# A change to a kernel

A Trainium2 kernel in raw Bass. Each change is traced through the code before it is run; then its result is given, and at the end why.

## The inputs

From the reference program:

~~~python
kernel_name = 'mk_adj_preln_d2_adj_r2_287347'
_drawn_inputs = setup_inputs
def setup_inputs(seed: int=0):
    np.random.seed(seed)
    _w = jnp.asarray
    def _rec_inputs():
        import jax
        import jax.numpy as jnp
        _gk = jax.random.key(seed)
        x = -0.0005207 + 1.001 * jax.random.normal(jax.random.fold_in(_gk, 1), (4096, 128), jnp.float32)
        _w = (1.0 + jnp.arange(4096, dtype=jnp.float32)) ** (-0.5)
        _w = _w / _w.mean()
        _pij = jnp.clip(0.000488281 * _w[:, None] * _w[None, :], 0.0, 1.0)
        _a = jax.random.uniform(jax.random.fold_in(_gk, 2), (4096, 4096)) < _pij
        _af = _a.astype(jnp.float32)
        adj = _af
        return (x, adj)
    x, adj = _rec_inputs()
    def _L0_gnn_setup():
        import jax, jax.numpy as jnp
        import numpy as np
        NEG_INF = -9000000000000000.0
        NEG_SLOPE = 0.2
        key = jax.random.key(seed)
        k1, k2, k3, k4 = jax.random.split(key, 4)
        N, d_in, d_out = (4096, 128, 128)
        x = jax.random.normal(k1, (N, d_in), dtype=jnp.float32)
        adj = jax.random.randint(k2, (N, N), 0, 2).astype(jnp.float32)
        W = jax.random.normal(k3, (d_in, d_out), dtype=jnp.float32) * (1.0 / np.sqrt(d_in))
        a = jax.random.normal(k4, (2 * d_out,), dtype=jnp.float32) * (1.0 / np.sqrt(2 * d_out))
        return {'x': x, 'adj': adj, 'W': W, 'a': a}
    _L0_gnn_all = _L0_gnn_setup()
    _L0_gnn_in = {k: v for k, v in _L0_gnn_all.items() if k in ('W', 'a')}
    del _L0_gnn_all
    def _L1_gnn_setup():
        import jax, jax.numpy as jnp
        import numpy as np
        N = 4096
        D = 128
        CUTOFF = 1.0
        MU = 1.0
        SIGMA = 0.5
        def sensitivity(r, mu, sigma):
            return jnp.exp(-(1.0 / r - 1.0 / mu) ** 2 / (2.0 * sigma * sigma))
        key = jax.random.key(seed)
        k_z, k_d, k_w = jax.random.split(key, 3)
        z = jax.random.normal(k_z, (N, D), dtype=jnp.float32)
        dist_matrix = jax.random.uniform(k_d, (N, N), dtype=jnp.float32) * 2.0 + 0.05
        W = jax.random.normal(k_w, (D, D), dtype=jnp.float32)
        B = jnp.zeros((D,), dtype=jnp.float32)
        return {'z': z, 'dist_matrix': dist_matrix, 'W': W, 'B': B}
    _L1_gnn_all = _L1_gnn_setup()
    _L1_gnn_in = {k: v for k, v in _L1_gnn_all.items() if k in ('W', 'B')}
    del _L1_gnn_all
    return {'x': x, 'adj': adj, 'L0_gnn_W': _L0_gnn_in['W'], 'L0_gnn_a': _L0_gnn_in['a'], 'L1_gnn_W': _L1_gnn_in['W'], 'L1_gnn_B': _L1_gnn_in['B']}
def setup_inputs(seed=0):
    import zlib
    import numpy as np
    out = dict(_drawn_inputs(seed))
    spreads = {'L1_gnn_B': (0.0, 0.1)}
    factors = {}
    for name, (base, spread) in spreads.items():
        noise = np.random.default_rng([zlib.crc32(name.encode()), seed]).standard_normal(out[name].shape)
        drawn = base * np.exp(spread * noise) if base else spread * noise
        out[name] = jnp.asarray(drawn.astype(out[name].dtype))
    for name, factor in factors.items():
        out[name] = (out[name] * factor).astype(out[name].dtype)
    return out
~~~

## The kernel

This version passes the check below. Parts that the changes do not touch are left out, as marked.

~~~python
import concourse.bass as bass
from concourse import mybir
from contextlib import ExitStack
REDUCE_MAX = bass.bass_isa.ReduceOp.max
N, D, P = 4096, 128, 128
NB = N // P
SG = 4
HR = N // SG
KB = HR // P
CC = 4
CW = N // CC
HK = 4
CHUNKS = SG * CC * 2
# ... lines 14 to 16 left out
QA, AA, ONE, WH, SS, DD, TW = 0, 1, 2, 3, 131, 132, 133
# ... lines 18 to 24 left out
TINY = 1.0e-30
EPS = 1e-5
SLOPE = 0.2
RANGE = 20.0
MASKED = -3.0e38
BELOW_ONE = 1.0 - 2.0 ** -24
EDGE = 4096.0
TAKEN = -1.0
SKIPPED = 8192.0
GE = 8
RING_GROUPS = 4
LANES = 16
# ... lines 37 to 43 stand in the diff
    for i in range(1, n):
        at = int((low + (high - low) * i / n) ** 2) // 8 * 8
        if all(abs(at - b) >= 16 for b in bounds):
            bounds.add(at)
    bounds = sorted(bounds)
    return [(lo // BW, lo % BW, lo % BW + hi - lo) for lo, hi in zip(bounds, bounds[1:])]
SEGMENTS = [segments(n) for n in (21, 14, 11, 10)]
def chunk(i):
    s = i // (2 * CC)
    first = 1 if s == 0 else s
    return s, (first + i % (2 * CC) // 2) % CC, i % 2
def is_diagonal(i):
    s, c, _ = chunk(i)
    return s == c
def column_step(s):
    return next(n for n in range(CC * s, CC * s + CC) if chunk(2 * n)[1] == 0)
PIECES = [((0, 1, 2, 3), 32, 16, 32), ((4, 5, 6, 7), 24, 16, 16), ((8, 9, 10, 11), 24, 8, 32),
          ((12, 13, 14), 16, 8, 16), ((15,), 8, 0, 16)]
SUPER_OF_PIECE = [steps[0] // CC for steps, _, _, _ in PIECES]
# ... lines 63 to 76 left out
MAX_LANE = max(LANE_SLOTS)
MAX_SLOTS = max(slots for _, slots, _, _ in PIECES)
MERGE_COL, SHARED_COL = 64, 192
def half_at(t):
    return t % 2 * (KB // 2) + t // 2
def piece_segments(n):
    s = SUPER_OF_PIECE[n]
    columns = {chunk(2 * step)[1] for step in PIECES[n][0]}
    return [x for x in SEGMENTS[s] if x[0] // 2 in columns]
NCAND = max(len(piece_segments(n)) for n in range(len(PIECES))) * 8
DVE_CHECKED = [0, 1, 2, 4, 6, 10, 11, 14, 18, 20, 23, 27]
ACT_CHECKED = [i for i in range(CHUNKS) if i not in DVE_CHECKED]
# ... lines 89 to 94 stand in the diff
DECODE_SHARED_AT = {10: 0, 18: 1, 26: 2}
QUAD_SCORES_AT, PAIR_SCORES_AT = 2, 4
HUB_ORDER = [2, 3, 4, 5, 6, 7, 0, 1]
HUB_AT = {6: [0], 7: [1], 9: [2, 3], 10: [4], 11: [5, 6], 12: [7]}
# ... lines 99 to 108 stand in the diff
EPILOGUE_AT = {20: 0, 28: 1}
OWN_WEIGHTS_AT = {8: 0, 17: 1, 25: 2, CHUNKS: 3}
ADD_OWN_AT = {13: 0, 21: 1, 30: 2}
def gnn_program(nc, x, adj, w0, a0, w1, b1, out):
    fp32, bf16, fp8, i32, u32 = (mybir.dt.float32, mybir.dt.bfloat16, mybir.dt.float8e4, mybir.dt.int32,
                                 mybir.dt.uint32)
    ALU, ACT, AX = mybir.AluOpType, mybir.ActivationFunctionType, mybir.AxisListType
    adj_chunks = adj.rearrange("(s h k p) (c n) -> s c h p k n", s=SG, h=2, k=HK, p=P, n=CW)
    adj_tiles = adj.rearrange("(s p k) n -> s k p n", p=P, k=KB)
    x_octants = x.rearrange("(s p h k) d -> s h p k d", s=SG, p=P, h=2, k=HK)
    out_supers = out.rearrange("(s p k) d -> s p k d", s=SG, p=P, k=KB)
    out_tiles = out.rearrange("(s p k) d -> s k p d", p=P, k=KB)
# ... lines 121 to 123 left out
    with ctx:
        def sb(name, shape, dt=fp32):
            return ctx.enter_context(nc.sbuf_tensor(name, shape, dt))
        def sem(name):
            return ctx.enter_context(nc.semaphore(name))
        ring = sb("adj_ring", [P, AR, HK * CW])
# ... lines 130 to 133 left out
        whe = sb("whe", [P, NB, TW])
# ... lines 135 to 144 left out
        trash_a = sb("trash_a", [P, HK * CW], fp8)
# ... lines 146 to 194 left out
        r_quad = sb("r_quad", [P, 2, KB * 32])
        r_pair = sb("r_pair", [P, 2, HK * 32])
        shared_slots = sb("shared_slots", [32, 32])
        shared_i = sb("shared_i", [P, KB], i32)
        shared_empty = sb("shared_empty", [P, KB], i32)
        shared_lane = sb("shared_lane", [P, KB], i32)
        shared_column = sb("shared_column", [P, KB], i32)
        shared_index = sb("shared_index", [P, 2, KB], i32)
        shared_on = sb("shared_on", [P, 2, KB, KB, HK])
        edge_w = sb("edge_w", [P, GE, KB])
        full = sb("full", [P, len(PIECES), 3])
        bad_v = sb("bad_v", [P, NVC])
# ... lines 207 to 213 stand in the diff
        ends_all = sb("ends_all", [P, 4])
# ... lines 215 to 221 stand in the diff
        top_s = sb("top_s", [P, 1])
        top_l = sb("top_l", [P, 1])
        neg_top = sb("neg_top", [P, 1])
        den = sb("den", [P, 1])
        ring_hi = ring[:, :, :].bitcast(bf16).rearrange("p r (n two) -> p r n two", two=2)[:, :, :, 1]
        bits = bits_i[:, :, :, :].bitcast(fp32)
        w0T = hub_w[:, 0, 0, :]
        s_by_bit = hub_w[:, 1, :, :].rearrange("p b i -> p (b i)")[:, 0:NB * KB]
        hub_rows = hub_w[:, 0, :, :].rearrange("p b i -> p (b i)")[:, 0:E1]
        trash_v = summed[:, :, :].bitcast(fp8).rearrange("p k n -> p (k n)")[:, 0:HK * CW]
        general_mem = spread[:, :, :, :].rearrange("p b e l -> p (b e l)")
        ones, w1_sb, b1_sb, x1_tile, h2, h2T = (general_mem[:, n * D:(n + 1) * D] for n in range(6))
# ... lines 234 to 250 left out
        def diagonal_of(i):
            slot = ring[:, i % AR, :]
            return bass.AP(slot.tensor, slot.offset + i % 2 * HK * P, [list(slot.ap[0]), [CW + P, HK], [1, P]])
        bank = [ctx.enter_context(nc.psum_tensor(f"bank{n}", [P, 512], fp32)) for n in range(8)]
# ... lines 255 to 260 left out
        w_loaded, a_loaded, hub_whe_loaded = sem("w_loaded"), sem("a_loaded"), sem("hub_whe_loaded")
        x_loaded = [sem(f"x_loaded{o}") for o in range(XO)]
        adj_ready = [sem(f"adj_ready{c}") for c in range(AR)]
        small_set, ident_set, mask_step, masks_set, code_set, tail_set = (
            sem(n) for n in ("small_set", "ident_set", "mask_step", "masks_set", "code_set", "tail_set"))
        w0T_done, w0T_copied, wa_done, wa_copied = (
            sem(n) for n in ("w0T_done", "w0T_copied", "wa_done", "wa_copied"))
        stats_set, moments_set, std_set, rstd_set, shift_set, hn_done, hT_done, hT_copied = (
            sem(n) for n in ("stats_set", "moments_set", "std_set", "rstd_set", "shift_set", "hn_done", "hT_done", "hT_copied"))
        whe_done, whe_copied = sem("whe_done"), sem("whe_copied")
        ends_step, ends_reduced, dmax_set, end_max_set, a_set, qa_set, sd_set, pair_done, self_set = (
            sem(n) for n in ("ends_step", "ends_reduced", "dmax_set", "end_max_set", "a_set", "qa_set", "sd_set",
                             "pair_done", "self_set"))
        s_by_bit_set, s_slots_done, r_slots_set, r_rows_done, r_rows_set = (
            sem(n) for n in ("s_by_bit_set", "s_slots_done", "r_slots_set", "r_rows_done", "r_rows_set"))
        checked_v, signed, checked_a, diag_cleared, diag_clean, packed, scanned = (
            sem(n) for n in ("checked_v", "signed", "checked_a", "diag_cleared", "diag_clean", "packed", "scanned"))
        hub_turned, hub_kept, r_hub_set, hub_scaled, hub_w_set, hub_added, hub_rows_set, hub_spread = (
            sem(n) for n in ("hub_turned", "hub_kept", "r_hub_set", "hub_scaled", "hub_w_set", "hub_added", "hub_rows_set",
                             "hub_spread"))
        col_turned, col_scaled, hub_square_clear, col_w_set, col_added = (
            sem(n) for n in ("col_turned", "col_scaled", "hub_square_clear", "col_w_set", "col_added"))
        picked, removed, full_seen, placed_set, words_done, decode_step, index_set, bits_set, table_stored = (
            sem(n) for n in ("picked", "removed", "full_seen", "placed_set", "words_done", "decode_step", "index_set", "bits_set",
                             "table_stored"))
        gathered = [sem(f"gathered{g}") for g in range(RING_GROUPS)]
        last_gathered = [sem(f"last_gathered{e}") for e in range(LAST_TURNS)]
        part_weighed, part_masked = sem("part_weighed"), sem("part_masked")
        weight_step, spread_set, scattered, acc_read, epilogue_step, stored = (
            sem(n) for n in ("weight_step", "spread_set", "scattered", "acc_read", "epilogue_step",
                             "stored"))
        part_spread, part_scattered, part_inverse, part_finished, own_w_set, own_added = (
            sem(n) for n in ("part_spread", "part_scattered", "part_inverse", "part_finished", "own_w_set", "own_added"))
        shared_set, s_by_quad_set, quads_done, r_quad_set, merged, shared_cand_set, shared_picked, shared_removed = (
            sem(n) for n in ("shared_set", "s_by_quad_set", "quads_done", "r_quad_set", "merged", "shared_cand_set",
                             "shared_picked", "shared_removed"))
# ... lines 297 to 303 stand in the diff
            sem(n) for n in ("g0_vec", "g0_exp", "g0_tr", "g0_ev", "g0_mm", "g0_std", "g0_h2tr",
                             "g0_h2T", "g0_msg"))
        g1_loaded, g1_vec, g1_act, g1_tr, g1_ev, g1_mm, g1_row_free = (
            sem(n) for n in ("g1_loaded", "g1_vec", "g1_act", "g1_tr", "g1_ev", "g1_mm", "g1_row_free"))
        def gathered_upto(g):
            return 16 * sum(ROWS_OF_GROUP[m] for m in range(g % RING_GROUPS, g + 1, RING_GROUPS))
        block = ctx.enter_context(nc.Block())
        @block.sync
        def _(sp):
            def load_chunk(i):
                s, c, h = chunk(i)
                sp.dma_start(ring[:, i % AR, :].rearrange("p (k n) -> p k n", k=HK),
# ... lines 316 to 323 left out
            for i in range(AR, CHUNKS):
# ... lines 325 to 330 left out
                if old in DVE_CHECKED:
                    sp.wait_ge(checked_v, DVE_CHECKED.index(old) + 1)
                else:
                    sp.wait_ge(checked_a, ACT_CHECKED.index(old) + 1)
# ... lines 335 to 341 left out
            sp.wait_ge(flag_set, 1)
            general = sp.value_load(flag[0:1, 0:1])
# ... lines 344 to 376 left out
        def _(pool):
# ... lines 378 to 381 left out
            nc.gpsimd.tensor_scalar(offdiag[:, :], ident[:, :], -1.0, 1.0, ALU.mult, ALU.add).then_inc(code_set, 1)
# ... lines 383 to 398 left out
            for b in range(N // BW):
                nc.gpsimd.memset(code_w[64:128, b, :], float(BW * b // 64)).then_inc(code_set, 1)
# ... lines 401 to 405 left out
            nc.gpsimd.memset(whe[:, :, ONE], 1.0).then_inc(tail_set, 1)
# ... lines 407 to 413 left out
            for s in range(SG):
                pool.dma_start(table_supers[s], whe[:, s * KB:(s + 1) * KB, :]).then_inc(table_stored, 16)
            pool.wait_ge(table_stored, 16 * SG)
            pool.dma_start(hub_whe[:, :], table[0:P, :]).then_inc(hub_whe_loaded, 16)
            for g in range(GROUPS):
                n = PIECE_OF_GROUP[g]
                if IS_SHARED[g]:
                    pool.wait_ge(shared_index_set, n + 1)
                elif g == FIRST_GROUP[n]:
                    pool.wait_ge(index_set, n + 1)
                if g < RING_GROUPS:
                    pool.wait_ge(whe_done, 2 * XO)
                else:
                    pool.wait_ge(scattered, g - RING_GROUPS + 1)
                for t in range(ROWS_OF_GROUP[g]):
                    at = (g - FIRST_GROUP[n]) * GE + t
                    row_of = shared_index[:, n % 2, t:t + 1] if IS_SHARED[g] else index[:, n % 3, at:at + 1]
                    pool.indirect_dma_start(
                        out=rows[:, g % RING_GROUPS * GE + t, :], out_offset=None, in_=table,
# ... lines 433 to 438 stand in the diff
            pe.wait_ge(w_loaded, 16)
            nc.tensor.transpose(bank[7][:, 0:D], w0_sb[:, 0:D], ident[:, :]).then_inc(w0T_done, 1)
            pe.wait_ge(w0T_copied, 1)
            pe.wait_ge(a_loaded, 16)
            nc.tensor.matmul(bank[6][:, 0:2], w0T, a_sb[:, :], start=True, stop=True).then_inc(wa_done, 1)
            def transpose_h(n):
                pe.wait_ge(hn_done, n + 1)
                if n >= 2:
                    pe.wait_ge(hT_copied, n - 1)
                for b in range(4):
                    last = nc.tensor.transpose(bank[4 + n % 2][:, b * P:(b + 1) * P],
                                               hn_block(4 * n + b), ident[:, :])
# ... lines 451 to 461 left out
            def turn_hub(i):
# ... lines 463 to 466 left out
                columns = ring_hi[:, i % AR, 0:CW].rearrange("p (m b) -> p b m", b=KB)
# ... lines 468 to 472 left out
            def turn_columns(i):
# ... lines 474 to 485 left out
                for k in range(HK):
                    if s + h + k:
                        last = nc.tensor.matmul(to[:, k * P:(k + 1) * P], ring_hi[:, i % AR, k * CW:k * CW + P],
                                                ident_bf[:, :], start=True, stop=True, skip_group_check=True)
                last.then_inc(col_turned, 1)
            def pack(i):
# ... lines 492 to 498 left out
                if i in CLEANED:
                    pe.wait_ge(diag_clean, CLEANED.index(i) + 1)
                ks = [k for k in range(h * HK, (h + 1) * HK) if s or k]
                for half in range(2):
# ... lines 503 to 508 left out
                    for k in ks:
                        row_at = k % HK * CW + half * BW
                        own = k * P - half * BW
                        if i in CLEANED and 0 <= own < BW:
# ... lines 513 to 528 left out
            def row_scores(s, half):
# ... lines 530 to 542 left out
                for b in range(4):
                    nb = KB * s + 4 * half + b
                    last = nc.tensor.transpose(to[:, b * P:(b + 1) * P], whe[:, nb, SS:SS + 1].broadcast_to([P, P]),
                                               ident[:, :])
                last.then_inc(r_rows_done, 1)
            def hub_group(m):
# ... lines 549 to 551 left out
                for b in range(4):
                    last = nc.tensor.matmul(bank[7][:, 0:E1], hub_w[:, m % 2, b, :],
                                            whe[:, 4 * HUB_ORDER[m] + b, ONE:ONE + E1],
                                            start=(m + b == 0), stop=(m + b == XO + 2))
                last.then_inc(hub_added, 1)
            def place(n):
                to = bank[4] if n == 0 else bank[7]
                if n == 0:
                    pe.wait_ge(hub_kept, 2 * CC)
                elif n == 2:
                    pe.wait_ge(r_rows_set, 2 * SG)
                elif n == 4:
                    pe.wait_ge(shared_on_set, n)
                else:
                    pe.wait_ge(col_w_set, 2 * SUPER_OF_PIECE[n] + 2)
                pe.wait_ge(picked, sum(ROUNDS[:n + 1]))
                pe.wait_ge(shared_set, 7)
                for q in range(HK):
                    at = MERGE_COL + q * REST[n]
                    last = nc.tensor.matmul(to[0:32, at:at + REST[n]], own_lane[:, q, :],
                                            slots[:, LANE_SLOTS[n]:LANE_SLOTS[n] + REST[n]],
                                            start=True, stop=True, skip_group_check=True)
                last.then_inc(merged, 1)
                if LANE_GROUPS[n]:
                    pe.wait_ge(placed_set, n + 1)
                    for g in range(LANE_GROUPS[n]):
                        last = nc.tensor.matmul(to[:, g * GE:(g + 1) * GE], placed[:, g, :], turn_of_p[:, :],
                                                start=True, stop=True, skip_group_check=True)
                    last.then_inc(words_done, 1)
# ... lines 581 to 596 left out
            def add_columns(s):
# ... lines 598 to 607 left out
                for t in range(KB):
                    last = nc.tensor.matmul(acc_of(t), weights[:, t, :], hub_whe[:, ONE:ONE + E1], start=(t % 3 == 0),
                                            stop=True, skip_group_check=True)
                last.then_inc(col_added, 1)
            def add_own(s):
                pe.wait_ge(own_w_set, s + 1)
                for t in range(KB):
                    last = nc.tensor.matmul(acc_of(t), own_w[:, t, :], whe[:, s * KB + t, ONE:ONE + E1], start=False,
                                            stop=True, skip_group_check=True)
                last.then_inc(own_added, 1)
            def scatter_turn(g, t):
                whole = ROWS_OF_GROUP[g] == GE
                turn = t if whole else t // 2
                at = t if whole else half_at(t)
                return nc.tensor.matmul(acc_of(t), spread[:, g % 2, at * KB:(at + 1) * KB, :],
                                        rows[:, g % RING_GROUPS * GE + turn, ONE:ONE + E1], start=False, stop=True,
                                        skip_group_check=True)
            def scatter(g):
                pe.wait_ge(gathered[g % RING_GROUPS], gathered_upto(g))
                pe.wait_ge(spread_set, g + 1)
                for t in range(KB):
                    last = scatter_turn(g, t)
# ... lines 630 to 637 stand in the diff
                pe.wait_ge(part_spread, e + 1)
                for t in (2 * e, 2 * e + 1):
                    last = scatter_turn(GROUPS - 1, t)
                last.then_inc(part_scattered, 1)
            def spread_hub():
                pe.wait_ge(hub_rows_set, 1)
                where = ident[:, :].rearrange("p (m t) -> p t m", t=KB)
                for t in range(KB):
                    last = nc.tensor.matmul(acc_of(t)[0:P // KB, :], where[:, t, :], hub_rows, start=False,
                                            stop=True, skip_group_check=True)
                last.then_inc(hub_spread, 1)
            transpose_h(0)
# ... lines 650 to 659 left out
            for i in range(CHUNKS):
# ... lines 661 to 671 left out
                if i in PLACE_AT:
                    place(PLACE_AT[i])
                for m in HUB_AT.get(i - 1, ()):
                    hub_group(m)
                if i == SPREAD_HUB_AT:
                    spread_hub()
                if i in ADD_COLUMNS_AT:
                    add_columns(ADD_COLUMNS_AT[i])
                if i == PLACE_LATE_AT:
                    place(3)
                if i in ADD_OWN_AT:
                    add_own(ADD_OWN_AT[i])
                if i in SCATTER_AT:
                    scatter(SCATTER_AT[i])
                if i in PLACE_SHARED_AT:
# ... lines 687 to 692 stand in the diff
            add_columns(SG - 1)
            add_own(SG - 1)
            scatter(8)
            scatter(9)
            scatter_last(0)
            scatter_last(1)
            scatter_last(2)
            scatter_last(3)
            count_bad()
            def general_transposes(tr, ev, t):
                for n in range(8):
                    if n >= 4:
# ... lines 705 to 710 left out
            pe.wait_ge(flag_set, 1)
            general = pe.value_load(flag[0:1, 0:1])
            with pe.If(general != 0):
# ... lines 714 to 721 left out
                with pe.Fori(0, NB) as t:
# ... lines 723 to 725 left out
                    for jb in range(NB):
                        last = nc.tensor.matmul(bank[4][:, 0:D], g_wT[:, jb * P:(jb + 1) * P], whe[:, jb, WH:WH + D],
# ... lines 728 to 744 left out
        def _(act):
# ... lines 746 to 767 left out
            def copy_projection(n):
                for half in range(2):
                    act.wait_ge(whe_done, 2 * n + half + 1)
                    nb = 4 * n + 2 * half
                    nc.scalar.activation(whe[:, nb:nb + 2, WH:TW],
                                         bank[6 + half][:, 0:2 * (D + 2)].rearrange("p (b n) -> p b n", b=2),
                                         ACT.Copy).then_inc(whe_copied, 1)
            def keep_hub(i):
                c = chunk(i)[1]
                for half in range(2):
                    act.wait_ge(hub_turned, i + half + 1)
                    nc.scalar.activation(hub_mask[:, KB * c + 4 * half:KB * c + 4 * half + 4, :],
                                         bank[4 + half][:, :].rearrange("p (b i) -> p b i", b=4),
                                         ACT.Copy, saturate=False).then_inc(hub_kept, 1)
            def check(i):
                n = ACT_CHECKED.index(i)
                act.wait_ge(adj_ready[i % AR], (i // AR + 1) * 16)
                if n >= 1:
                    act.wait_ge(checked_a, n)
# ... lines 787 to 792 stand in the diff
                act.wait_ge(r_rows_done, 2 * s + half + 1)
                if s:
                    act.wait_ge(col_scaled, s)
                    act.wait_ge(r_hub_set, 1)
                source = bank[4 + half] if s == 0 else bank[5 + half] if s == 1 else bank[7]
                nc.scalar.activation(r_rows[:, 4 * half:4 * half + 4, :],
                                     source[:, :].rearrange("p (b i) -> p b i", b=4), ACT.Exp,
                                     scale=-(1 - SLOPE)).then_inc(r_rows_set, 1)
            def own_weights(s):
                act.wait_ge(self_set, 1)
                if s:
                    act.wait_ge(own_added, s)
# ... lines 805 to 821 left out
            row_weights(0, 0)
            row_weights(0, 1)
            act.wait_ge(dmax_set, 1)
            nc.scalar.activation(whe[:, :, AA], whe[:, :, DD], ACT.Exp, bias=neg_dmax[:, :]).then_inc(a_set, 1)
            nc.scalar.activation(whe[:, :, QA], whe[:, :, DD], ACT.Exp, scale=SLOPE, bias=neg_dmax[:, :]).then_inc(qa_set, 1)
# ... lines 827 to 831 left out
            for i in range(CHUNKS):
                for s, half in ROW_WEIGHTS_AT.get(i, ()):
                    row_weights(s, half)
# ... lines 835 to 852 left out
                if i in ACT_CHECKED:
                    check(i)
# ... lines 855 to 861 left out
            act.wait_ge(flag_set, 1)
            general = act.value_load(flag[0:1, 0:1])
# ... lines 864 to 885 left out
        def _(dve):
            def mask(ins, n):
                ins.then_inc(mask_step, 1)
                dve.wait_ge(mask_step, n)
            mask(nc.vector.memset(iota[:, 0:1], 0.0), 1)
            for n in range(7):
                w = 1 << n
                mask(nc.vector.tensor_scalar(iota[:, w:2 * w], iota[:, 0:w], float(w), None, ALU.add), 2 + n)
# ... lines 894 to 897 left out
            mask(nc.vector.tensor_tensor(part_of[:, :], part_mod[:, 0:1], quarter_of[:, :], ALU.add), 14)
            nc.vector.tensor_scalar(ident[:, :], iota[:, :], part_of[:, :], None, ALU.is_equal).then_inc(ident_set, 1)
            dve.wait_ge(ident_set, 1)
            nc.vector.tensor_reduce(lane_of_p[:, :], ident[:, :].rearrange("p (l j) -> p l j", j=KB), AX.X,
                                    ALU.add).then_inc(mask_step, 1)
            nc.vector.tensor_reduce(turn_of_p[:, :], ident[:, :].rearrange("p (l j) -> p j l", j=KB), AX.X,
                                    ALU.add).then_inc(mask_step, 1)
            nc.vector.tensor_reduce(bit_of_m[:, :], ident[:, :].rearrange("p (k l) -> p k l", k=KB), AX.X,
                                    ALU.add).then_inc(mask_step, 1)
            nc.vector.tensor_reduce(lane_of_m[:, :], ident[:, :].rearrange("p (k l) -> p l k", k=KB), AX.X,
                                    ALU.add).then_inc(mask_step, 1)
# ... lines 909 to 929 left out
            def check(i):
                n = DVE_CHECKED.index(i)
                dve.wait_ge(adj_ready[i % AR], (i // AR + 1) * 16)
                if n:
                    dve.wait_ge(checked_v, n)
                nc.vector.scalar_tensor_tensor(trash_v, ring[:, i % AR, :], 1.0, ring[:, i % AR, :],
                                               ALU.is_ge, ALU.not_equal,
                                               accum_out=bad_v[:, n:n + 1], saturate=False).then_inc(checked_v, 1)
            def clear_diagonal(i):
                dve.wait_ge(checked_v, DVE_CHECKED.index(i) + 1)
# ... lines 940 to 943 left out
            def clean_diagonal(i):
                dve.wait_ge(adj_ready[i % AR], (i // AR + 1) * 16)
                dve.wait_ge(code_set, 1)
                if i >= 8:
                    dve.wait_ge(packed, i - 7 if i % 2 == 0 else i - 7)
                nc.vector.tensor_tensor(clean[:, i % 2, :, :], diagonal_of(i),
                                        offdiag[:, :].rearrange("p (o n) -> p o n", o=1).broadcast_to([P, HK, P]),
                                        ALU.mult).then_inc(diag_clean, 1)
# ... lines 952 to 963 left out
            def pick(n):
# ... lines 965 to 973 left out
                nc.vector.tensor_reduce(full[:, n, 0:1], cand[:, 0:w].rearrange("p (g e) -> p g e", e=8)[:, :, 7],
                                        AX.X, ALU.max)
# ... lines 976 to 994 left out
            def pick_shared(n):
# ... lines 996 to 1002 left out
                nc.vector.tensor_tensor(shared_cand[:, 0:w].rearrange("p (q r) -> p q r", q=HK),
                                        source[0:32, MERGE_COL:MERGE_COL + w].rearrange("p (q r) -> p q r", q=HK),
                                        iota[0:32, 0:HK].rearrange("p (q o) -> p q o", o=1).broadcast_to([32, HK, REST[n]]),
                                        ALU.add).then_inc(shared_cand_set, 1)
# ... lines 1007 to 1027 left out
            def decode_shared(n):
                w = TURNS[n]
                source = (bank[4] if n == 0 else bank[7])[:, SHARED_COL:SHARED_COL + w]
                def step(ins):
                    ins.then_inc(shared_step, 1)
# ... lines 1033 to 1037 left out
                step(nc.vector.tensor_scalar(shared_empty[:, 0:w], source, HK * EDGE, SKIPPED, ALU.is_lt, ALU.mult))
# ... lines 1039 to 1053 left out
                step(nc.vector.tensor_tensor(
                    lane_is[:, 0:w, :], shared_lane[:, 0:w].rearrange("p (e o) -> p e o", o=1).broadcast_to([P, w, HK]),
                    lane_number[:, :].rearrange("p (o q) -> p o q", o=1).broadcast_to([P, w, HK]), ALU.is_equal))
# ... lines 1057 to 1064 left out
            def decode(n):
# ... lines 1066 to 1072 left out
                nc.vector.tensor_scalar(empty_i[:, 0:w], source[:, 0:w], EDGE, SKIPPED, ALU.is_lt,
# ... lines 1074 to 1166 left out
            def hub(m):
# ... lines 1168 to 1172 left out
                dve.wait_ge(hub_kept, 2 * (next(i for i in range(0, 2 * CC, 2) if chunk(i)[1] == n // 2) // 2) + n % 2 + 1)
                if m >= 2:
                    dve.wait_ge(hub_added, m - 1)
                for b in range(4):
                    nb = 4 * n + b
                    last = nc.vector.tensor_scalar(hub_w[:, m % 2, b, :], r_hub[:, :], whe[:, nb, QA:QA + 1],
                                                   whe[:, nb, AA:AA + 1], ALU.mult, ALU.max)
# ... lines 1180 to 1206 left out
            def epilogue(s):
# ... lines 1208 to 1215 left out
                for n, (lo, hi) in enumerate(LAST_PARTS):
                    dve.wait_ge(epilogue_step, 3 * s + n + 1)
                    for t in range(lo, hi):
                        own = x_sb[:, s * KB + t, :]
                        last = nc.vector.scalar_tensor_tensor(own, acc_of(t)[:, 1:E1], rden[:, t:t + 1], own, ALU.mult,
                                                              ALU.add)
                last.then_inc(acc_read, 1)
            def finish_last(n):
# ... lines 1224 to 1230 left out
                for t in range(lo, hi):
                    own = x_sb[:, (SG - 1) * KB + t, :]
                    last = nc.vector.scalar_tensor_tensor(own, acc_of(t)[:, 1:E1], rden[:, t:t + 1], own, ALU.mult, ALU.add)
                last.then_inc(part_finished, 1)
            def judge_early():
                def verdict(ins, n):
                    ins.then_inc(verdict_step, 1)
                    dve.wait_ge(verdict_step, n)
                dve.wait_ge(checked_v, NVC)
                dve.wait_ge(full_seen, len(PIECES))
                dve.wait_ge(shared_seen, len(PIECES))
                dve.wait_ge(end_max_set, 1)
                nc.vector.tensor_reduce(verdicts[:, 1:2], bad_v[:, :], AX.X, ALU.max).then_inc(verdict_step, 1)
                verdict(nc.vector.tensor_reduce(verdicts[:, 2:3], full[:, :, :].rearrange("p s n -> p (s n)"), AX.X, ALU.max), 2)
                verdict(nc.vector.tensor_scalar(verdicts[:, 1:2], verdicts[:, 1:2], 0.0, None, ALU.is_le), 3)
                verdict(nc.vector.tensor_scalar(verdicts[:, 2:3], verdicts[:, 2:3], EDGE, verdicts[:, 1:2],
# ... lines 1247 to 1265 stand in the diff
            moments(1)
            dve.wait_ge(wa_done, 1)
            nc.vector.tensor_copy(w0_sb[:, D:D + 2], bank[6][:, 0:2]).then_inc(wa_copied, 1)
            moments(2)
            for o in range(XO):
                deviation_inverse(o)
                if o + MOMENTS_AHEAD < XO:
                    moments(o + MOMENTS_AHEAD)
            for i in range(2):
                check(i)
            nc.vector.tensor_reduce(kq_of_m[:, :, :], ident[:, :].rearrange("p (k q c) -> p k c q", k=KB, q=HK), AX.X,
                                    ALU.add).then_inc(shared_set, 1)
            nc.vector.tensor_reduce(quad_of_m[:, :], lane_of_m[:, :].rearrange("p (q c) -> p q c", q=HK), AX.X,
                                    ALU.add).then_inc(mask_step, 1)
            nc.vector.tensor_reduce(quad_of_e[:, :], ident[:, :].rearrange("p (q j) -> p q j", q=HK), AX.X,
                                    ALU.add).then_inc(shared_set, 1)
            nc.vector.tensor_reduce(hq_of_e[:, :], ident[:, :].rearrange("p (x j) -> p x j", x=2 * HK), AX.X,
                                    ALU.add).then_inc(mask_step, 1)
            nc.vector.tensor_reduce(quad_of_tq[:, :], ident[0:32, 0:32].rearrange("p (t q) -> p q t", q=HK), AX.X,
                                    ALU.add).then_inc(mask_step, 1)
            nc.vector.tensor_reduce(turn_of_tq[:, :], ident[0:32, 0:32].rearrange("p (t q) -> p t q", q=HK), AX.X,
                                    ALU.add).then_inc(shared_set, 1)
            nc.vector.tensor_reduce(pair_of_tq[:, :], ident[0:32, 0:32].rearrange("p (u x) -> p x u", u=HK), AX.X,
                                    ALU.add).then_inc(mask_step, 1)
            nc.vector.tensor_reduce(half_of_tq[:, :], ident[0:32, 0:32].rearrange("p (u x) -> p u x", u=HK), AX.X,
                                    ALU.add).then_inc(shared_set, 1)
            nc.vector.tensor_scalar(own_lane[:, :, :].rearrange("p c (t q) -> p c t q", t=KB),
                                    ident[:, :].rearrange("p (q c t) -> p c t q", q=HK, c=HK), float(HK), None,
# ... lines 1294 to 1304 left out
            for n, (col, op, neg) in enumerate(((DD, ALU.max, False), (DD, ALU.min, True),
                                                (SS, ALU.max, False), (SS, ALU.min, True))):
                nc.vector.tensor_reduce(ends[:, n:n + 1], whe[:, :, col], AX.X, op, negate=neg).then_inc(ends_step, 1)
            nc.vector.tensor_tensor(sd_sum[:, :], whe[:, :, SS], whe[:, :, DD], ALU.add).then_inc(sd_set, 1)
            nc.vector.tensor_tensor(s_by_bit.rearrange("p (n k) -> p n k", k=KB),
                                    whe[:, :, SS:SS + 1].broadcast_to([P, NB, KB]),
                                    bit_of_m[:, :].rearrange("p (o k) -> p o k", o=1).broadcast_to([P, NB, KB]),
                                    ALU.mult).then_inc(s_by_bit_set, 1)
            dve.wait_ge(shared_set, 7)
            nc.vector.tensor_tensor(s_by_quad.rearrange("p (n x) -> p n x", x=32),
                                    whe[:, :, SS:SS + 1].broadcast_to([P, NB, 32]),
                                    kq_of_m[:, :, :].rearrange("p (o k) c -> p o (k c)", o=1).broadcast_to([P, NB, 32]),
                                    ALU.mult).then_inc(s_by_quad_set, 1)
            dve.wait_ge(ends_reduced, 1)
# ... lines 1319 to 1327 stand in the diff
                if i == 5:
                    dve.wait_ge(pair_done, 1)
                    dve.wait_ge(a_set, 1)
                    nc.vector.scalar_tensor_tensor(w_self[:, :], pair_ii[:, :], 1.0, whe[:, :, AA], ALU.max,
                                                   ALU.mult).then_inc(self_set, 1)
                    dve.wait_ge(r_rows_set, 2)
                    dve.wait_ge(s_slots_done, 1)
                    nc.vector.tensor_copy(r_hub[:, :].rearrange("p (l t) -> p l t", t=KB),
                                          r_rows[:, :, 0:LANES].rearrange("p t l -> p l t")).then_inc(r_hub_set, 1)
                    dve.wait_ge(self_set, 1)
                if i in DECODE_AT:
                    decode(DECODE_AT[i])
                    pick_shared(DECODE_AT[i])
                if i in DECODE_SHARED_AT:
                    decode_shared(DECODE_SHARED_AT[i])
                if chunk(i - 1)[1] == 0:
                    column(i - 1)
                if i in SCAN_AT:
# ... lines 1346 to 1351 stand in the diff
                    weigh(WEIGH_AT[i])
                if i in EPILOGUE_AT:
                    epilogue(EPILOGUE_AT[i])
            decode_shared(3)
# ... lines 1356 to 1364 stand in the diff
            weigh_last(1)
# ... lines 1366 to 1372 stand in the diff
            dve.wait_ge(flag_set, 1)
            general = dve.value_load(flag[0:1, 0:1])
            with dve.If(general != 0):
                nc.vector.memset(ones, 1.0).then_inc(g_ones, 1)
                for n in range(8):
                    if n >= 1:
                        dve.wait_ge(g_drow, n)
                    nc.vector.tensor_tensor(g_diag_d.rearrange("p (k i) -> p k i", k=GB),
                                            ident[:, :].rearrange("p (o i) -> p o i", o=1).broadcast_to([P, GB, P]),
                                            whe[:, GB * n:GB * (n + 1), DD:DD + 1].broadcast_to([P, GB, P]),
                                            ALU.mult).then_inc(g_diag, 1)
                dve.wait_ge(g_drow_set, 8)
                dve.wait_ge(g_b1, 16)
                dve.wait_ge(g_x, 16 * XO)
                with dve.Fori(0, NB) as t:
                    def step(ins, n):
                        ins.then_inc(g0_vec, 1)
# ... lines 1390 to 1396 left out
                    step(nc.vector.tensor_tensor(g_score, g_score, row, ALU.add), 3)
                    step(nc.vector.tensor_scalar(s_tile[:, :], whe[:, bass.ds(t, 1), SS], 1.0, None, ALU.mult), 4)
                    step(nc.vector.tensor_reduce(top[:, :], g_score, AX.X, ALU.max), 5)
                    step(nc.vector.tensor_scalar(g_score, g_score, s_tile[:, :], None, ALU.add), 6)
                    step(nc.vector.scalar_tensor_tensor(g_score, g_score, SLOPE, g_score, ALU.mult, ALU.max), 7)
                    step(nc.vector.tensor_tensor(top_s[:, :], top[:, :], s_tile[:, :], ALU.add), 8)
# ... lines 1403 to 1408 left out
                    step(nc.vector.scalar_tensor_tensor(x1_tile, bank[4][:, 0:D], rden[:, 0:1],
                                                        x_sb[:, bass.ds(t, 1), :], ALU.mult, ALU.add), 12)
# ... lines 1411 to 1418 left out
                    step(nc.vector.tensor_tensor(msg[:, bass.ds(t, 1), :], bank[6][:, 0:D], b1_sb, ALU.add), 18)
                with dve.Fori(0, NB) as t:
                    def step(ins, n):
                        ins.then_inc(g1_vec, 1)
                        dve.wait_ge(g1_vec, G1_STEPS * t + n)
                    dve.wait_ge(g1_loaded, t * 16 + 16)
                    step(nc.vector.tensor_scalar(g_wT, g_adj, 0.0, TINY, ALU.is_equal, ALU.mult), 1)
                    step(nc.vector.tensor_tensor(g_weight, g_adj, g_wT, ALU.add), 2)
# ... lines 1427 to 1431 left out
                    for c in range(SG):
                        columns = slice(c * HR, (c + 1) * HR)
                        last = nc.vector.scalar_tensor_tensor(
                            g_weight[:, columns].rearrange("p (k q) -> p k q", k=KB),
                            g_adj[:, columns].rearrange("p (q k) -> p k q", k=KB), 1.0,
                            g_score[:, columns].rearrange("p (k q) -> p k q", k=KB), ALU.is_lt, ALU.mult)
# ... lines 1438 to 1440 left out
                    step(nc.vector.tensor_tensor(g_out, bank[4][:, 0:D], x_sb[:, bass.ds(t, 1), :],
                                                 ALU.add), 6)
# ... lines 1443 to 1456 left out
~~~

## The check

Each version is built for the chip and then run in the instruction-level simulator with its race detector on. The run must end, and the outputs must be finite and agree with the reference within bounds. A version can fail by a data race, a semaphore race, a deadlock, NaN or inf, wrong values, a read of memory that it has not written, or a refusal by the build. The simulator fills memory that was never written with NaN and refuses most reads of bytes that still belong to an earlier tile. The race detector takes semaphore waits and drains, with what follows from them, as order. Queue order serves between TensorE's matmuls and transposes, except in the row-tile case below; on another engine it does not order a compute instruction's write after an earlier compute instruction's read, whatever the distance. It also counts as data races, when nothing orders them, two engines on one PSUM bank and 32-partition quadrant, reads included; two matmuls from different row tiles of one tiling mode into one bank and quadrant; and two Pool instructions in which different Q7 cores both read or both write the same 16 partitions, the cores being counted from each operand's start partition. A wait on an engine's compute instruction covers its earlier compute instructions. Most reads of SBUF or PSUM bytes last written under another tensor's name are refused, padding included.

## Change 1, to the kernel above

~~~diff
--- before.py
+++ after.py
@@ -37,7 +37,7 @@
 STEPS = SG * CC
 LAST_PARTS = [(0, 3), (3, 6), (6, KB)]
 STORES = SG - 1 + len(LAST_PARTS)
-VERDICTS = 9
+VERDICTS = 6
 def segments(n):
     bounds = {P} | {BW * b for b in range(1, N // BW + 1)}
     low, high = P ** 0.5, N ** 0.5
@@ -89,6 +89,7 @@
 CLEARED = 6
 CLEANED = [i for i in range(CHUNKS) if is_diagonal(i) and i != CLEARED]
 NVC, NAC = len(DVE_CHECKED), len(ACT_CHECKED)
+CHECK_AT = {26 if i == 23 else i: i for i in DVE_CHECKED}
 SCAN_AT = {2 * n + 2: n for n in range(STEPS - 1)}
 PICK_AT = {8: 0, 16: 1, 24: 2, 30: 3}
 DECODE_AT = {9: 0, 17: 1, 25: 2, 31: 3}
@@ -99,10 +100,12 @@
 HUB_ROWS_AT = 14
 SPREAD_HUB_AT = 16
 ROW_SCORES_AT = {9: [(1, 0), (1, 1)], 18: [(2, 0)], 19: [(2, 1)], 22: [(3, 0)], 23: [(3, 1)]}
-ROW_WEIGHTS_AT = {10: [(1, 0), (1, 1)], 19: [(2, 0)], 20: [(2, 1)], 23: [(3, 0)], 24: [(3, 1)]}
-WEIGH_AT = {13: 0, 15: 1, 18: 2, 21: 3, 24: 4, 25: 5, 28: 6, 31: 7}
-SCATTER_AT = {14: 0, 16: 1, 19: 2, 22: 3, 24: 4, 26: 5, 31: 6}
-PLACE_AT = {8: 0, 16: 1, 24: 2}
+ROW_WEIGHTS_AT = {10: [(1, 0), (1, 1)], 19: [(2, 0)], 20: [(2, 1)], 23: [(3, 1)]}
+ROW_WEIGHTS_AMID = {22: (3, 0)}
+WEIGH_AT = {13: 0, 17: 1, 18: 2, 21: 3, 25: 4, 26: 5, 28: 6, 31: 7}
+SCATTER_AT = {14: 0, 17: 1, 19: 2, 22: 3, 25: 4, 26: 5, 31: 6}
+PLACE_AT = {8: 0}
+PLACE_BEHIND = {15: 1, 23: 2}
 PLACE_SHARED_AT = {9: 0, 17: 1, 25: 2, 30: 3}
 PLACE_LATE_AT = 29
 ADD_COLUMNS_AT = {13: 0, 21: 1, 29: 2}
@@ -207,7 +210,6 @@
         signs = sb("signs", [P, NAC])
         sizes = sb("sizes", [P, NAC])
         excess = sb("excess", [P, NAC])
-        plain = sb("plain", [P, NAC])
         verdicts = sb("verdicts", [P, 3])
         rden = sb("rden", [P, KB])
         ends = sb("ends", [P, 4])
@@ -215,7 +217,7 @@
         neg_dmax = sb("neg_dmax", [P, 1])
         end_max = sb("end_max", [P, 1])
         good = sb("good", [P, 1])
-        bad = sb("bad", [P, 1])
+        bad = sb("bad", [P, NAC + 1])
         flag = sb("flag", [P, 1], i32)
         s_tile = sb("s_tile", [P, 1])
         top = sb("top", [P, 1])
@@ -297,7 +299,8 @@
         shared_placed_set, shared_seen, shared_done, shared_step, shared_index_set, shared_on_set = (
             sem(n) for n in ("shared_placed_set", "shared_seen", "shared_done", "shared_step", "shared_index_set",
                              "shared_on_set"))
-        verdict_step, bad_reduced, flag_set = sem("verdict_step"), sem("bad_reduced"), sem("flag_set")
+        verdict_step, scalar_judged, bad_reduced, flag_set = (
+            sem(n) for n in ("verdict_step", "scalar_judged", "bad_reduced", "flag_set"))
         g_x, g_w1, g_b1, g_ones, g_loaded, g_diag, g_drow, g_drow_set = (
             sem(n) for n in ("g_x", "g_w1", "g_b1", "g_ones", "g_loaded", "g_diag", "g_drow", "g_drow_set"))
         g0_vec, g0_exp, g0_tr, g0_ev, g0_mm, g0_std, g0_h2tr, g0_h2T, g0_msg = (
@@ -433,6 +436,13 @@
                         in_offset=bass.IndirectOffsetOnAxis(ap=row_of.bitcast(u32), axis=0),
                         bounds_check=N - 1, oob_is_err=False).then_inc(
                             last_gathered[t] if g == GROUPS - 1 else gathered[g % RING_GROUPS], 16)
+            pool.wait_ge(checked_a, NAC)
+            nc.gpsimd.tensor_scalar(excess[:, :], sizes[:, :], 2.0, None, ALU.mult).then_inc(scalar_judged, 1)
+            pool.wait_ge(scalar_judged, 1)
+            nc.gpsimd.tensor_tensor(excess[:, :], excess[:, :], signs[:, :], ALU.add).then_inc(scalar_judged, 1)
+            pool.wait_ge(scalar_judged, 2)
+            nc.gpsimd.tensor_scalar(bad[:, 0:NAC], excess[:, :], float(HK * CW), 0.5, ALU.is_equal,
+                                    ALU.is_lt).then_inc(scalar_judged, 1)
         @block.tensor
         def _(pe):
             pe.wait_ge(ident_set, 1)
@@ -630,8 +640,9 @@
                 last.then_inc(scattered, 1)
             def count_bad():
                 pe.wait_ge(verdict_step, VERDICTS)
+                pe.wait_ge(scalar_judged, 3)
                 pe.wait_ge(shared_on_set, len(PIECES))
-                nc.tensor.matmul(bank[7][0:1, 0:1], whe[:, 0, ONE:ONE + 1], bad[:, :], start=True,
+                nc.tensor.matmul(bank[7][0:1, 0:NAC + 1], whe[:, 0, ONE:ONE + 1], bad[:, :], start=True,
                                  stop=True).then_inc(bad_reduced, 1)
             def scatter_last(e):
                 pe.wait_ge(last_gathered[e], 16)
@@ -687,6 +698,8 @@
                     place_shared(PLACE_SHARED_AT[i])
                 for s, half in ROW_SCORES_AT.get(i, ()):
                     row_scores(s, half)
+                if i in PLACE_BEHIND:
+                    place(PLACE_BEHIND[i])
             place(4)
             scatter(7)
             place_shared(4)
@@ -787,6 +800,8 @@
                 nc.scalar.activation(trash_a[:, :], ring[:, i % AR, :], ACT.Sign, bias=below_one[:, :], scale=-1.0,
                                      accum_out=signs[:, n:n + 1], saturate=False).then_inc(signed, 1)
                 act.wait_ge(signed, n + 1)
+                if i in ROW_WEIGHTS_AMID:
+                    row_weights(*ROW_WEIGHTS_AMID[i])
                 nc.scalar.activation(trash_a[:, :], ring[:, i % AR, :], ACT.Abs,
                                      accum_out=sizes[:, n:n + 1], saturate=False).then_inc(checked_a, 1)
             def row_weights(s, half):
@@ -1247,19 +1262,10 @@
                                                 ALU.is_lt, ALU.mult), 4)
                 verdict(nc.vector.tensor_scalar(good[:, :], end_max[:, :], RANGE, verdicts[:, 2:3],
                                                 ALU.is_le, ALU.mult), 5)
-            def judge_scalar_checks():
-                def verdict(ins, n):
-                    ins.then_inc(verdict_step, 1)
-                    dve.wait_ge(verdict_step, n)
-                dve.wait_ge(checked_a, NAC)
-                verdict(nc.vector.scalar_tensor_tensor(excess[:, :], sizes[:, :], 2.0, signs[:, :],
-                                                       ALU.mult, ALU.add), 6)
-                verdict(nc.vector.tensor_scalar(plain[:, :], excess[:, :], float(HK * CW), None, ALU.is_equal), 7)
-                verdict(nc.vector.tensor_reduce(verdicts[:, 0:1], plain[:, :], AX.X, ALU.min), 8)
-                verdict(nc.vector.tensor_scalar(bad[:, :], verdicts[:, 0:1], good[:, :], 0.5, ALU.mult, ALU.is_lt), 9)
+                verdict(nc.vector.tensor_scalar(bad[:, NAC:NAC + 1], good[:, :], 0.5, None, ALU.is_lt), 6)
             def set_flag():
                 dve.wait_ge(bad_reduced, 1)
-                nc.vector.tensor_copy(flag[0:1, :], bank[7][0:1, 0:1]).then_inc(flag_set, 1)
+                nc.vector.tensor_reduce(flag[0:1, :], bank[7][0:1, 0:NAC + 1], AX.X, ALU.max).then_inc(flag_set, 1)
             moments(0)
             dve.wait_ge(w0T_done, 1)
             nc.vector.tensor_copy(w0T, bank[7][:, 0:D]).then_inc(w0T_copied, 1)
@@ -1319,9 +1325,7 @@
             nc.vector.tensor_scalar(neg_dmax[:, :], ends_all[:, 0:1], -1.0, None, ALU.mult).then_inc(dmax_set, 1)
             nc.vector.tensor_reduce(end_max[:, :], ends_all[:, :], AX.X, ALU.max).then_inc(end_max_set, 1)
             for i in range(2, CHUNKS):
-                if i in CLEANED:
-                    clean_diagonal(i)
-                if i in DVE_CHECKED:
+                if i in CHECK_AT and CHECK_AT[i] == i:
                     check(i)
                 if i == CLEARED:
                     clear_diagonal(i)
@@ -1346,6 +1350,10 @@
                     scan(SCAN_AT[i])
                 if i in PICK_AT:
                     pick(PICK_AT[i])
+                if i in CLEANED and i >= 2 * CC + 2:
+                    clean_diagonal(i)
+                if i in CHECK_AT and CHECK_AT[i] < i:
+                    check(CHECK_AT[i])
                 for m in HUB_AT.get(i, ()):
                     hub(m)
                 if i in WEIGH_AT:
@@ -1356,9 +1364,9 @@
             scan(STEPS - 1)
             pick(4)
             pick_shared(4)
+            judge_early()
             epilogue(2)
             decode_shared(4)
-            judge_early()
             weigh(8)
             weigh(9)
             weigh_last(0)
@@ -1366,7 +1374,6 @@
             weigh_last(2)
             weigh_last(3)
             finish_last(0)
-            judge_scalar_checks()
             finish_last(1)
             finish_last(2)
             set_flag()
~~~

### Trace

1. Hunks in order.
- `VERDICTS` goes from 9 to 6.
- `CHECK_AT` is new and sends check 23 to trip 26.
- `ROW_WEIGHTS_AT` loses (3,0), which moves into `ROW_WEIGHTS_AMID` at 22. `WEIGH_AT`, `SCATTER_AT` and `PLACE_AT` shift, and `PLACE_BEHIND` {15: 1, 23: 2} is new.
- `plain` goes, and `bad` widens to [P, NAC+1].
- Semaphore `scalar_judged` is new.
- Pool gains three instructions on `excess`, `sizes`, `signs` and `bad`.
- `count_bad` waits for `scalar_judged` 3 and writes `bank[7][0:1, 0:NAC+1]`.
- `place` may run at the end of a PE trip.
- ScalarE runs `row_weights` between Sign and Abs.
- `judge_early` gains verdict 6, `judge_scalar_checks` goes, and `set_flag` becomes a max reduce.
- In the DVE loop the first `clean_diagonal` call goes, and a guarded one is put after `pick`. `check` is split in two.
- `judge_early` moves ahead of `epilogue(2)`, and the `judge_scalar_checks` call goes.

2. Verdict count. In `judge_early` the first reduce increments without its own wait, then verdicts 2, 3, 4, 5 and the new 6 follow. That gives 6 increments against `VERDICTS = 6`. It agrees.

3. Pool judging. `DVE_CHECKED` has 12 entries, so NAC = 32 - 12 = 20. `pool.wait_ge(checked_a, NAC)` comes after Abs number 20, and that wait covers earlier ScalarE instructions, so `signs` is covered too. The chain through `scalar_judged` 1 and 2 orders `excess` between its write and its reads. The third instruction writes `bad[:, 0:20]`, and DVE writes column 20, so the bytes are disjoint. All operands are in SBUF, as the Trainium skill's PSUM page requires of GpSimd. The value test: equal to 4096 gives 1, and 1 < 0.5 gives 0, so a clean lane yields 0. That is the intended sense.

4. Does the matmul have its operands and room? `count_bad` waits for verdict 6 and `scalar_judged` 3, so all 21 columns of `bad` are written. The output is [1, 21] fp32, which is 84 bytes of one 2 KiB bank. `set_flag` waits for `bad_reduced`, then takes the max of 21 nonnegative counts into i32. This closes.

5. Moved check 23. `CHECK_AT[i] == i` holds for the trips 2, 4, 6, 10, 11, 14, 18, 20 and 27. At i = 26, `CHECK_AT[26] = 23 < 26` runs `check(23)`. Its index in `DVE_CHECKED` is 10 and `check(27)` has index 11, so the order of `checked_v` is kept. Entries 0 and 1 run before the loop. Total: 9 + 1 + 2 = 12 = NVC.

6. Row weights amid a check. Chunk 22 is not in `DVE_CHECKED`, so ScalarE checks it. The order of `row_weights` becomes (2,1) at 20, (3,0) inside 22, (3,1) at 23, which is the same sequence as before. Its wait `r_rows_done >= 7` comes from PE `row_scores(3, 0)` in trip 22. The printed lines show no PE need of ScalarE's Abs of chunk 22 before that. Lines 530 to 542 and 661 to 671 are left out, so that order cannot be read further.

7. The moved cleaning. First `CLEANED` is worked out from `chunk`. For s = 0, `first` = 1, so c = 1, 2, 3, 0 for the pairs (0,1), (2,3), (4,5), (6,7). The diagonal chunks are 6 and 7. For s = 1, chunks 8 and 9 have c = 1. For s = 2 they are 16 and 17, and for s = 3 they are 24 and 25. With `CLEARED = 6` removed, `CLEANED = [7, 8, 9, 16, 17, 24, 25]`, seven entries.

8. Which of them are still cleaned? The only call printed after the change is `if i in CLEANED and i >= 2 * CC + 2`, that is i >= 10. Trip 7: 7 >= 10 is false. Trips 8 and 9: false. Trips 16, 17, 24 and 25: true. Could another call serve 7, 8 and 9? The loop body from `if i == 5` through `if i in SCAN_AT` is printed whole and holds none. The old loop called it for all seven entries, and the unchanged hidden lines were beside that loop already, where an extra call would have given surplus increments ahead of the indexed waits. The diff adds no call for the early three. So `diag_clean` receives 4 increments in place of 7.

9. The consumer. In `pack(i)` stand `if i in CLEANED:` and `pe.wait_ge(diag_clean, CLEANED.index(i) + 1)`. `pack(7)` wants 1, `pack(8)` 2, `pack(9)` 3, `pack(16)` 4 and `pack(25)` 7. The first increment now available is that of `clean_diagonal(16)` on DVE.

10. Can DVE reach that increment while PE stands at `pack(7)`? `clean_diagonal(16)` does `dve.wait_ge(packed, i - 7)`, which is 9. The increment of `packed` is in left-out lines. With one per chunk, which is how i - 7 = 9 names chunk 8, the previous user of clean slot 0, PE has made 7 by the time it stops at `pack(7)`. DVE also meets `scan(3)` in trip 8, whose waits are left out. Either way PE waits for DVE's `diag_clean` and DVE waits for PE.

11. Does this rest on the hidden increment? Suppose `packed` counted faster and `clean_diagonal(16)` ran. `diag_clean` would still end at 4, while `pack(17)` wants 5, `pack(24)` 6 and `pack(25)` 7. Those waits can never be met on any schedule. PE's queue stops there, and `count_bad`, `bad_reduced` and `flag_set` never come, so every engine that waits for `flag_set` hangs too.

12. Later cleaning positions, briefly. For 16, 17, 24 and 25 the call now follows `scan` of the same trip. `scan(7)` in trip 16 concerns step 7 (chunks 14 and 15), which PE packs without needing chunk 16's clean copy. No further cycle arises from the new place itself.

13. Moved `place`. At PE trips 15 and 23, `place(1)` and `place(2)` wait for `picked` of DVE trips 16 and 24. `pick(1)` sits behind `scan(7)`, on chunks 14 and 15. Whether `pack(15)` precedes the end of PE trip 15 is in left-out lines. This is a lesser question, and PE has already stopped at `pack(7)` long before.

14. Weighing. Verdict counts, the Pool chain, `bad` and the deferred check all close. The dropped cleaning of chunks 7, 8 and 9 leaves a semaphore three increments short. It is certain on every schedule and is met early, at `pack(7)`. Chunk 7 is never read dirty, since the wait blocks first, so wrong values do not come ahead. No race was found on the way to that point. The forecast is a deadlock.

Verdict before the run: it deadlocks (chance of passing: 3 in 100).

### Result

The version deadlocked.

~~~text
DeadlockException: Deadlock detected!
simulate(): machine quiescent with 51 timeline(s) still parked — deadlock:
  core 0 I-1020: parked on SemWait { wait: SyncWait { sync_type: semaphore, id: 155, ant_name: Some("diag_clean"), wait_mode: sem_ge_imm, wait_value: Some(1), wait_reg: None }, receive_overhead_ns: 29 }
  core 0 I-1038: parked on Devic
~~~

## Trying a fix

Step 8 found this fault. The parked wait on `diag_clean` for value 1 is step 9's `pack(7)`: `CLEANED.index(7) + 1`. The later line is cut at "Devic". Chunks 7, 8 and 9 need their early cleaning call back; the four later ones keep the new place.

~~~diff
--- before.py
+++ after.py
@@ -1326,4 +1326,6 @@
             nc.vector.tensor_reduce(end_max[:, :], ends_all[:, :], AX.X, ALU.max).then_inc(end_max_set, 1)
             for i in range(2, CHUNKS):
+                if i in CLEANED and i < 2 * CC + 2:
+                    clean_diagonal(i)
                 if i in CHECK_AT and CHECK_AT[i] == i:
                     check(i)
~~~

The two guards, below 10 and from 10 on, split all seven entries of `CLEANED` without overlap, so `diag_clean` reaches 7 in index order. Chunks 7, 8 and 9 are cleaned where the passing kernel did it, with the same waits. What could still show was hidden by the early stop, such as the `place` calls behind trips 15 and 23, and `judge_early` ahead of `decode_shared(4)`. Those orders look likely to hold. Chance of passing: 86 in 100.

The patched version passed the check.

The run confirms that the three early cleanings were what the version lacked, and that the orders left as likely, `judge_early` ahead of `decode_shared(4)` and the `place` calls behind trips 15 and 23, hold in the simulator; the patched version was not run on a chip. The patch cures the fault: `clean` is written again as well as the semaphore raised. It gives up nothing of the change, and no other printed place needs mending.

## Why change 1 failed

The rule comes from the code: a wait for a count needs increments that add up to its value, and an indexed wait needs the calls for all earlier entries too. Before the change, one call under `if i in CLEANED` alone served all seven entries, in the order in which `pack` counts them.

A chip would hang too, since an unsatisfiable set of semaphore waits is among the usual causes of hangs in the debugging page of the Trainium skill; not run there.

The trace in hindsight. The forecast was right. Step 8 decided it by evaluating the guard for each entry of `CLEANED`, and steps 9 to 11 carried it to the wait that the message shows.

Step 10 assumed one `packed` increment per chunk, from left-out lines; step 11 made the verdict independent of that. Step 12 is false for trips 17 and 25: `SCAN_AT` has only even keys, so no `scan` runs in those trips, and the call merely stands behind the `if i in SCAN_AT` lines. The verdict does not rest on it. Steps 6 and 13 left doubts resting on left-out lines: `row_weights` amid the check of chunk 22, and `place(1)` and `place(2)` at the end of PE trips 15 and 23. The patched version keeps both edits and passed, so the check found no fault in them.

To carry over. When a call that raises a semaphore is moved within a loop under a new index guard, list the indices that satisfy the guard and compare their count and order with every indexed wait on that semaphore.
